# A change to a kernel

A Trainium2 kernel in Tile. Each change is traced through the code before it is run; then its result is given, and at the end why.

## The inputs

From the reference program:

~~~python
kernel_name = 'mk_seq_preln_d1_jaxref_r8_1a4176'
_drawn_inputs = setup_inputs
def setup_inputs(seed: int=0):
    np.random.seed(seed)
    _w = jnp.asarray
    def _L0_attn_setup():
        import jax, jax.numpy as jnp
        import numpy as np
        NUM_HEADS = 8
        MAXLEN = 256
        NEG = -4294967295.0
        def silu(x):
            return x * jax.nn.sigmoid(x)
        key = jax.random.key(seed)
        ks = jax.random.split(key, 6)
        B, S, D = (4, 256, 128)
        std = 0.02
        return {'x': jax.random.normal(ks[0], (B, S, D), jnp.float32), 'Wq': jax.random.normal(ks[1], (D, D), jnp.float32) * std, 'Wk': jax.random.normal(ks[2], (D, D), jnp.float32) * std, 'Wv': jax.random.normal(ks[3], (D, D), jnp.float32) * std, 'Wu': jax.random.normal(ks[4], (D, D), jnp.float32) * std, 'rel_bias': jax.random.normal(ks[5], (2 * MAXLEN - 1, NUM_HEADS), jnp.float32) * std}
    _L0_attn_in = _L0_attn_setup()
    def _L0_ffn_setup():
        import jax, jax.numpy as jnp
        import numpy as np
        D_MODEL = 128
        HIDDEN = 512
        NUM_EXPERTS = 8
        TOP_K = 2
        key = jax.random.key(seed)
        k_x, k_g, k_in, k_out = jax.random.split(key, 4)
        bound_in = 1.0 / HIDDEN
        bound_out = 1.0 / D_MODEL
        x = jax.random.normal(k_x, (2, 256, D_MODEL), dtype=jnp.float32)
        w_gate = jax.random.uniform(k_g, (NUM_EXPERTS, D_MODEL), dtype=jnp.float32, minval=-D_MODEL ** (-0.5), maxval=D_MODEL ** (-0.5))
        w_in = jax.random.uniform(k_in, (NUM_EXPERTS, HIDDEN, D_MODEL), dtype=jnp.float32, minval=-bound_in, maxval=bound_in)
        w_out = jax.random.uniform(k_out, (NUM_EXPERTS, D_MODEL, HIDDEN), dtype=jnp.float32, minval=-bound_out, maxval=bound_out)
        return {'x': x, 'w_gate': w_gate, 'w_in': w_in, 'w_out': w_out}
    _L0_ffn_in = _L0_ffn_setup()
    _d = {'L0_attn_x': _L0_attn_in['x'], 'L0_attn_Wq': _L0_attn_in['Wq'], 'L0_attn_Wk': _L0_attn_in['Wk'], 'L0_attn_Wv': _L0_attn_in['Wv'], 'L0_attn_Wu': _L0_attn_in['Wu'], 'L0_attn_rel_bias': _L0_attn_in['rel_bias'], 'L0_ffn_w_gate': _L0_ffn_in['w_gate'], 'L0_ffn_w_in': _L0_ffn_in['w_in'], 'L0_ffn_w_out': _L0_ffn_in['w_out']}
    _x0 = _d['L0_attn_x']
    _d['L0_attn_x'] = jax.random.normal(jax.random.fold_in(jax.random.key(seed), 1), (4, 1024, 128), dtype=_x0.dtype)
    del _x0
    return _d
def setup_inputs(seed=0):
    import zlib
    import numpy as np
    out = dict(_drawn_inputs(seed))
    spreads = {}
    factors = {'L0_attn_Wq': 8.0,
     'L0_attn_Wk': 8.0,
     'L0_attn_Wv': 8.0,
     'L0_attn_Wu': 8.0,
     'L0_attn_rel_bias': 8.0,
     'L0_ffn_w_gate': 200.0,
     'L0_ffn_w_in': 200.0,
     'L0_ffn_w_out': 200.0}
    for name, (base, spread) in spreads.items():
        noise = np.random.default_rng([zlib.crc32(name.encode()), seed]).standard_normal(out[name].shape)
        drawn = base * np.exp(spread * noise) if base else spread * noise
        out[name] = jnp.asarray(drawn.astype(out[name].dtype))
    for name, factor in factors.items():
        out[name] = (out[name] * factor).astype(out[name].dtype)
    return out
~~~

## The kernel

This version passes the check below.

~~~python
from contextlib import ExitStack
import concourse.bass as bass
import concourse.tile as tile
from concourse import mybir
from concourse.masks import make_identity
from concourse._compat import with_exitstack
F32 = mybir.dt.float32
BF16 = mybir.dt.bfloat16
AF = mybir.ActivationFunctionType
ALU = mybir.AluOpType
AX = mybir.AxisListType
PSUM = bass.MemoryType.PSUM
DRAM = bass.MemoryType.DRAM
P = 128
H = 8
HD = 16
NQ = 4
MAXLEN = 256
NEAR = 384
TAB = 512
SB = 512
TPB = SB // P
E = 8
HID = 512
EPS = 1e-5
NEG = -4294967295.0
SCALE = 1.0 / HD**0.5
OFF = -3.0e38
EULER = 2.718281828459045
@with_exitstack
def preln_silu_attention_moe(
    ctx: ExitStack,
    tc: tile.TileContext,
    x: bass.AP,
    wq: bass.AP,
    wk: bass.AP,
    wv: bass.AP,
    wu: bass.AP,
    rel_biasT: bass.AP,
    w_gateT: bass.AP,
    w_in: bass.AP,
    w_outT: bass.AP,
    out: bass.AP,
):
    nc = tc.nc
    B, S, D = x.shape
    NR = rel_biasT.shape[1]
    NT = S // P
    NB = S // SB
    NC = HID // P
    cpool = ctx.enter_context(tc.tile_pool(name="cpool", bufs=1))
    xpool = ctx.enter_context(tc.tile_pool(name="xpool", bufs=B))
    bpool = ctx.enter_context(tc.tile_pool(name="bpool", bufs=2))
    wpool = ctx.enter_context(tc.tile_pool(name="wpool", bufs=3))
    spool = ctx.enter_context(tc.tile_pool(name="spool", bufs=2))
    gpool = ctx.enter_context(tc.tile_pool(name="gpool", bufs=2))
    dpool = ctx.enter_context(tc.tile_pool(name="dram", bufs=1, space=DRAM))
    ps_s = ctx.enter_context(tc.tile_pool(name="ps_s", bufs=1, space=PSUM))
    ps_a = ctx.enter_context(tc.tile_pool(name="ps_a", bufs=1, space=PSUM))
    ps_y = ctx.enter_context(tc.tile_pool(name="ps_y", bufs=1, space=PSUM))
    ps_m = ctx.enter_context(tc.tile_pool(name="ps_m", bufs=2, space=PSUM))
    def misc():
        return ps_m.tile([P, SB], F32, tag="misc", name="misc")
    xs = [xpool.tile([P, NT, D], F32, tag="x", name=f"x{b}") for b in range(B)]
    def load_x(b, blk):
        t0 = blk * TPB
        nc.sync.dma_start(
            xs[b][:, t0 : t0 + TPB, :],
            x[b, blk * SB : (blk + 1) * SB, :].rearrange("(i p) d -> p i d", p=P),
        )
    NPAD = MAXLEN - 1 + TAB
    rb = cpool.tile([H, NPAD], F32, tag="rb", name="rb")
    nc.sync.dma_start(rb[:, NPAD - NR :], rel_biasT)
    load_x(0, 0)
    wcat = cpool.tile([P, 4, D], F32, tag="wcat", name="wcat")
    for i, w in ((1, wk), (0, wq), (2, wv), (3, wu)):
        nc.scalar.dma_start(wcat[:, i, :], w)
    nc.vector.tensor_copy(
        rb[:, : NPAD - NR], rb[:, NPAD - NR : NPAD - NR + 1].to_broadcast([H, NPAD - NR])
    )
    gates_d = dpool.tile([B * NB, E, SB], F32, tag="gates_d", name="gates_d")
    ext = dpool.tile([H, NPAD], F32, tag="ext", name="ext")
    nc.sync.dma_start(ext[:, :], rb)
    load_x(0, 1)
    near = cpool.tile([P, 2, NQ, TAB], F32, tag="near", name="near")
    for par in range(2):
        nc.sync.dma_start(
            near[:, par, :, :],
            bass.AP(
                ext.tensor, ext.offset + par * NPAD, [[1, P], [2 * NPAD, NQ], [1, TAB]]
            ),
        )
    cfar = cpool.tile([P, H], F32, tag="cfar", name="cfar")
    nc.scalar.dma_start(
        cfar, bass.AP(rel_biasT.tensor, rel_biasT.offset, [[0, P], [NR, H]])
    )
    def near_of(k0, par, d0, n):
        a = near[:, par, k0, TAB - 1 - d0 : TAB - d0]
        return bass.AP(a.tensor, a.offset, [list(a.ap[0]), [TAB, 2], [-1, n]])
    wgT = cpool.tile([P, E], F32, tag="wgT", name="wgT")
    nc.scalar.dma_start(wgT, w_gateT)
    experts_in = []
    for e0 in range(0, E, 2):
        if e0 in (0, 4):
            load_x(1, e0 // 4)
        if e0 % 4 == 0:
            room = gpool.tile([P, 2, 2, 2, NC, D], F32, tag="wide", name=f"w_in_out_{e0}")
        both = room[:, e0 // 2 % 2]
        for t, w in zip((both[:, 0], both[:, 1]), (w_in, w_outT)):
            nc.sync.dma_start(t, w[e0 : e0 + 2].rearrange("e (c p) d -> p e c d", p=P))
        experts_in.append(both)
    for n in range(2 * NB, B * NB):
        load_x(n // NB, n % NB)
    ident = cpool.tile([P, P], F32, tag="ident", name="ident")
    make_identity(nc, ident)
    mhalf = cpool.tile([P, TPB], F32, tag="mhalf", name="mhalf")
    nc.gpsimd.memset(mhalf, -0.5)
    wk2 = cpool.tile([P, 2, D], F32, tag="wk2", name="wk2")
    nc.vector.memset(wk2, 0.0)
    for par in range(2):
        nc.vector.tensor_copy(
            wk2[:, par, :].rearrange("p (k q c) -> p k q c", k=NQ, q=2)[:, :, par, :],
            wcat[:, 1, :].rearrange("p (k q c) -> p k q c", k=NQ, q=2)[:, :, par, :],
        )
    vps = [cpool.tile([P, NT, 2, NQ, 2, HD], F32, tag=f"vp{i}", name=f"vp{i}") for i in range(2)]
    euler = cpool.tile([P, TPB], F32, tag="euler", name="euler")
    ones8 = cpool.tile([P, H], BF16, tag="ones8", name="ones8")
    rank = cpool.tile([P, TPB, E], F32, tag="rank", name="rank")
    def constants():
        nc.vector.memset(vps[0], 0.0)
        nc.vector.tensor_scalar(cfar, cfar, SCALE, None, ALU.mult)
        nc.gpsimd.memset(ones8, 1.0)
        nc.gpsimd.affine_select(
            out=ones8, in_=ones8, compare_op=ALU.is_ge, fill=0.0,
            base=0, pattern=[[-HD, H]], channel_multiplier=1,
        )
        nc.gpsimd.affine_select(
            out=ones8, in_=ones8, compare_op=ALU.is_ge, fill=0.0,
            base=HD - 1, pattern=[[HD, H]], channel_multiplier=-1,
        )
        for par in range(2):
            diag = near[:, par, :, TAB - P :]
            nc.gpsimd.affine_select(
                out=diag, in_=diag, compare_op=ALU.is_ge, fill=NEG,
                base=P - 1, pattern=[[0, NQ], [-1, P]], channel_multiplier=-1,
            )
        nc.gpsimd.memset(euler, EULER)
        nc.gpsimd.iota(
            rank, pattern=[[0, TPB], [-1, E]], base=E, channel_multiplier=0,
            allow_small_or_imprecise_dtypes=True,
        )
        nc.vector.memset(vps[1], 0.0)
    wfold = cpool.tile([P, E, D], F32, tag="wfold", name="wfold")
    LATER = True
    def fold():
        for e0, both in zip(range(0, E, 2), experts_in):
            for e in range(2):
                yield 0.9, 0.0, 0.27, not LATER
                pt = misc()
                for c in range(NC):
                    nc.tensor.matmul(
                        pt[:, :D], both[:, 0, e, c, :], both[:, 1, e, c, :],
                        start=(c == 0), stop=(c == NC - 1),
                    )
                nc.scalar.copy(wfold[:, e0 + e, :], pt[:, :D])
    def layernorm_T(src, dst, copy):
        yield 0.0, 1.1, 0.0, LATER
        st = spool.tile([P, TPB, 3], F32, tag="st", name="st")
        for i in range(0, TPB, 2):
            nc.vector.bn_stats(
                st[:, i : i + 2, :].rearrange("p i s -> p (i s)"),
                src[:, i : i + 2, :].rearrange("p i d -> p d i"),
            )
        rs = spool.tile([P, TPB], F32, tag="rs", name="rs")
        nc.vector.tensor_scalar(rs, st[:, :, 2], 1.0 / D, EPS, ALU.mult, ALU.add)
        nm = spool.tile([P, TPB], F32, tag="nm", name="nm")
        nc.vector.tensor_scalar(nm, st[:, :, 1], -1.0, None, ALU.mult)
        rstd = spool.tile([P, TPB], F32, tag="rstd", name="rstd")
        nc.gpsimd.tensor_tensor(rstd, rs, mhalf, ALU.pow)
        xn = spool.tile([P, TPB, D], F32, tag="xn", name="xn")
        for i in range(TPB):
            nc.gpsimd.tensor_scalar(
                xn[:, i, :], src[:, i, :], nm[:, i : i + 1], rstd[:, i : i + 1],
                ALU.add, ALU.mult,
            )
        yield 0.0, 0.0, 0.0, LATER
        on_act = copy == nc.scalar.copy
        yield 0.45, 0.0 if on_act else 0.69, 0.58 if on_act else 0.0, LATER
        pt = misc()
        for i in range(TPB):
            nc.tensor.transpose(pt[:, i * P : (i + 1) * P], xn[:, i, :], ident)
        copy(dst, pt)
    batches = {}
    def prepare(b, blk):
        if blk == 0:
            batches[b] = {
                "qT": bpool.tile([P, S], F32, tag="qT", name=f"qT{b}"),
                "kT": bpool.tile([P, 2, S], F32, tag="kT", name=f"kT{b}"),
                "vu": bpool.tile([P, NT, 2 * D], F32, tag="vu", name=f"vu{b}"),
                "vp": vps[b % 2],
            }
        qT, kT, vu, vp = (batches[b][n] for n in ("qT", "kT", "vu", "vp"))
        t0 = blk * TPB
        s0 = blk * SB
        xnT = spool.tile([P, SB], F32, tag="xnT", name="xnT")
        yield from layernorm_T(xs[b][:, t0 : t0 + TPB, :], xnT, nc.scalar.copy)
        for par in range(2):
            yield 0.86, 0.0, 0.6, par == 0
            pt = misc()
            nc.tensor.matmul(pt, wk2[:, par, :], xnT, start=True, stop=True)
            nc.scalar.activation(kT[:, par, s0 : s0 + SB], pt, AF.Silu)
        yield 0.86, 0.7, 0.6, not LATER
        pt = misc()
        nc.tensor.matmul(pt, wcat[:, 0, :], xnT, start=True, stop=True)
        nc.scalar.activation(qT[:, s0 : s0 + SB], pt, AF.Silu)
        nz = spool.tile([P, 2, SB], BF16, tag="nz", name="nz")
        nc.vector.tensor_scalar(nz, kT[:, :, s0 : s0 + SB], 0.0, None, ALU.not_equal)
        for i0 in range(0, TPB, 2):
            yield 0.9, 0.0, 0.6, i0 == 0
            pt = misc()
            for i in range(i0, i0 + 2):
                nc.tensor.matmul(
                    pt[:, (i - i0) * 2 * D : (i - i0 + 1) * 2 * D],
                    xnT[:, i * P : (i + 1) * P],
                    wcat[:, 2:, :].rearrange("p w d -> p (w d)"),
                    start=True, stop=True,
                )
            nc.scalar.activation(
                vu[:, t0 + i0 : t0 + i0 + 2, :].rearrange("p i d -> p (i d)"), pt, AF.Silu
            )
        yield 0.6, 0.19, 0.0, LATER
        pt = misc()
        for i in range(TPB):
            for par in range(2):
                nc.tensor.matmul(
                    pt[:, i * H : (i + 1) * H], nz[:, par, i * P : (i + 1) * P], ones8,
                    start=(par == 0), stop=(par == 1),
                )
        kmask = spool.tile([P, TPB, H], F32, tag="kmask", name="kmask")
        nc.vector.tensor_scalar(
            kmask.rearrange("p i h -> p (i h)"), pt[:, : TPB * H], 0.0, None, ALU.not_equal
        )
        for par in range(2):
            nc.gpsimd.tensor_tensor(
                vp[:, t0 : t0 + TPB, par, :, par, :],
                vu[:, t0 : t0 + TPB, :D].rearrange("p i (k q c) -> p i k q c", k=NQ, q=2)[
                    :, :, :, par, :
                ],
                kmask.rearrange("p i (k q) -> p i k q", q=2)[:, :, :, par]
                .unsqueeze(3)
                .to_broadcast([P, TPB, NQ, HD]),
                ALU.mult,
            )
    def attend(b, blk):
        qT, kT, vp = (batches[b][n] for n in ("qT", "kT", "vp"))
        q0 = blk * SB
        acc = ps_a.tile([P, SB], F32, tag="av", name="av")
        batches[b]["acc", blk] = acc
        def extent(j):
            lo = max(q0, j * P)
            n = q0 + SB - lo
            d0 = lo - j * P
            return lo, n, d0, n if d0 == 0 else max(0, min(n, NEAR - d0))
        def near_columns(unit):
            return sum(extent(j)[3] for _, j in unit)
        jd = blk * TPB
        by_parity = [
            [[(par, j)] for j in range(jd + 1)] + [[(par, jd + 1), (par, jd + 3)]]
            for par in range(2)
        ]
        units = by_parity[0] + by_parity[1] + [[(0, jd + 2), (1, jd + 2)]]
        far = [u for u in units if near_columns(u) < SB // 2]
        rest = [u for u in units if near_columns(u) >= SB // 2]
        units = []
        while far or rest:
            if far:
                units.append(far.pop(0))
            if rest:
                units.append(rest.pop(0))
        last = units[-1][-1]
        def scores(unit):
            ps = ps_s.tile([P, NQ, SB], F32, tag="sc", name="sc")
            w = wpool.tile([P, NQ, SB], F32, tag="w", name="w")
            parts = []
            c = 0
            for par, j in unit:
                lo, n, d0, nn = extent(j)
                for k in range(NQ):
                    nc.tensor.matmul(
                        ps[:, k, c : c + n],
                        kT[k * 32 : (k + 1) * 32, par, j * P : (j + 1) * P],
                        qT[k * 32 : (k + 1) * 32, lo : lo + n],
                        start=True, stop=True,
                    )
                parts.append((par, j, c, n, d0, nn))
                c += n
            for par, j, c, n, d0, nn in parts:
                if nn < n:
                    for k in range(NQ):
                        h = 2 * k + par
                        nc.scalar.activation(
                            w[:, k, c + nn : c + n], ps[:, k, c + nn : c + n], AF.Silu,
                            bias=cfar[:, h : h + 1], scale=SCALE,
                        )
            for k0 in range(0, NQ, 2):
                c1 = 0
                for par, j, c, n, d0, nn in parts:
                    if nn:
                        nc.vector.tensor_tensor(
                            w[:, k0 : k0 + 2, c : c + nn],
                            ps[:, k0 : k0 + 2, c : c + nn],
                            near_of(k0, par, d0, nn),
                            ALU.add,
                        )
                        c1 = c + nn
                if c1:
                    nc.scalar.activation(
                        w[:, k0 : k0 + 2, :c1], w[:, k0 : k0 + 2, :c1], AF.Silu, scale=SCALE
                    )
            return parts, w
        def weigh(parts, w):
            for par, j, c, n, _, _ in parts:
                for k in range(NQ):
                    nc.tensor.matmul(
                        acc[k * 32 : (k + 1) * 32, SB - n :],
                        vp[:, j, par, k, :, :].rearrange("p q c -> p (q c)"),
                        w[:, k, c : c + n],
                        start=((par, j) == (0, 0)), stop=((par, j) == last),
                    )
        def load(unit):
            dve = act = 0.0
            for _, j in unit:
                _, n, _, nn = extent(j)
                if nn:
                    dve += 2 * (0.16 + 0.00208 * nn)
                    act += 2 * (0.1 + 0.0019 * nn)
                if nn < n:
                    act += 4 * (0.12 + 0.00095 * (n - nn))
            return dve, act
        return units, scores, weigh, load
    def weighed(b, blk):
        av_sb = spool.tile([P, SB], F32, tag="av_sb", name="av_sb")
        nc.scalar.copy(av_sb, batches[b]["acc", blk])
        closing[blk].add(finish(b, blk, av_sb))
    def finish(b, blk, av_sb):
        vu = batches[b]["vu"]
        t0 = blk * TPB
        yield 0.45, 0.69, 0.0, LATER
        pt = misc()
        for i in range(TPB):
            nc.tensor.transpose(pt[:, i * P : (i + 1) * P], av_sb[:, i * P : (i + 1) * P], ident)
        at = spool.tile([P, TPB, D], F32, tag="at", name="at")
        nc.vector.tensor_tensor(
            at, pt.rearrange("p (i d) -> p i d", d=D), vu[:, t0 : t0 + TPB, D:], ALU.mult
        )
        nc.gpsimd.tensor_tensor(
            xs[b][:, t0 : t0 + TPB, :], at, xs[b][:, t0 : t0 + TPB, :], ALU.add
        )
        yield from route(b, blk)
    def route(b, blk):
        x2 = xs[b]
        t0 = blk * TPB
        xT = spool.tile([P, SB], F32, tag="x2T", name="x2T")
        yield from layernorm_T(x2[:, t0 : t0 + TPB, :], xT, nc.vector.tensor_copy)
        yield 1.0, 0.19, 0.0, LATER
        pt = misc()
        for i in range(TPB):
            nc.tensor.matmul(
                pt[:, i * E : (i + 1) * E], xT[:, i * P : (i + 1) * P], wgT,
                start=True, stop=True,
            )
        lg = spool.tile([P, TPB, E], F32, tag="lg", name="lg")
        nc.vector.tensor_copy(lg.rearrange("p i e -> p (i e)"), pt[:, : TPB * E])
        def small(tag):
            return spool.tile([P, TPB], F32, tag=tag, name=tag)
        def eight(tag):
            return spool.tile([P, TPB, E], F32, tag=tag, name=tag)
        def wide(t):
            return t.unsqueeze(2).to_broadcast([P, TPB, E])
        def first_of_largest(v, k):
            m = small(f"m{k}")
            nc.vector.tensor_reduce(m, v, AX.X, ALU.max)
            oh = eight(f"oh{k}")
            nc.vector.tensor_tensor(oh, v, wide(m), ALU.is_equal)
            nc.vector.tensor_tensor(oh, oh, rank, ALU.mult)
            top = small(f"top{k}")
            nc.vector.tensor_reduce(top, oh, AX.X, ALU.max)
            nc.vector.tensor_tensor(oh, oh, wide(top), ALU.is_equal)
            return m, oh
        yield 0.0, 1.0, 0.0, LATER
        m1, oh1 = first_of_largest(lg, 1)
        yield 0.0, 1.6, 0.0, not LATER
        rest = eight("rest")
        nc.vector.scalar_tensor_tensor(rest, oh1, OFF, lg, ALU.mult, ALU.add)
        m2, oh2 = first_of_largest(rest, 2)
        d = small("d")
        nc.vector.tensor_tensor(d, m2, m1, ALU.subtract)
        ex = small("ex")
        nc.gpsimd.tensor_tensor(ex, euler, d, ALU.pow)
        yield 0.0, 0.0, 0.0, LATER
        yield 0.0, 1.0, 0.0, LATER
        den = small("den")
        nc.vector.tensor_scalar(den, ex, 1.0, None, ALU.add)
        g1 = small("g1")
        nc.vector.reciprocal(g1, den)
        g2 = small("g2")
        nc.vector.tensor_tensor(g2, ex, g1, ALU.mult)
        nc.vector.tensor_tensor(oh1, oh1, wide(g1), ALU.mult)
        nc.vector.tensor_tensor(oh2, oh2, wide(g2), ALU.mult)
        gates = eight("gates")
        nc.vector.tensor_tensor(gates, oh1, oh2, ALU.add)
        if (b, blk) == (B - 1, NB - 1):
            after.add(experts_at_once(b, blk, xT, gates))
            return
        yield 0.45, 0.0, 0.57, LATER
        pt = misc()
        for i in range(TPB):
            nc.tensor.transpose(pt[:E, i * P : (i + 1) * P], gates[:, i, :], ident)
        gT = spool.tile([E, SB], F32, tag="gT", name="gT")
        nc.scalar.copy(gT, pt[:E, :])
        nc.sync.dma_start(gates_d[b * NB + blk], gT)
        wide_g = gpool.tile([P, E, SB], F32, tag="wide", name="gated")
        nc.sync.dma_start(
            wide_g.rearrange("p e s -> p (e s)"),
            gates_d[b * NB + blk].rearrange("e s -> (e s)").partition_broadcast(P),
        )
        issued = slots_open
        while slots_open < issued + 4:
            yield 0.0, 0.0, 0.0, LATER
        twice = xT.unsqueeze(1).to_broadcast([P, 2, SB])
        for e0 in (0, 2):
            yield 0.0, 1.15, 0.0, e0 > 0
            for eng, e in ((nc.vector, e0), (nc.gpsimd, e0 + 4)):
                eng.tensor_tensor(wide_g[:, e : e + 2, :], wide_g[:, e : e + 2, :], twice, ALU.mult)
        yield 0.0, 0.0, 0.0, LATER
        after.add(experts(b, blk, wide_g))
    def experts(b, blk, gated):
        t0 = blk * TPB
        pt = ps_y.tile([P, SB], F32, tag="y", name="py")
        for i in range(TPB):
            for e0 in range(0, E, 4):
                yield 0.87, 0.0, 0.0, not LATER
                for e in range(e0, e0 + 4):
                    nc.tensor.matmul(
                        pt[:, i * D : (i + 1) * D],
                        gated[:, e, i * P : (i + 1) * P], wfold[:, e, :],
                        start=(e == 0), stop=(e == E - 1),
                    )
        yield 0.0, 0.69, 0.0, LATER
        y = spool.tile([P, TPB, D], F32, tag="y", name="y")
        nc.vector.tensor_tensor(
            y, pt.rearrange("p (i d) -> p i d", d=D), xs[b][:, t0 : t0 + TPB, :], ALU.add
        )
        store(b, blk, y)
    def experts_at_once(b, blk, xT, gates):
        t0 = blk * TPB
        EH = SB // D
        y = spool.tile([P, TPB, D], F32, tag="y", name="y")
        for i in (0, 2, 1, 3):
            if i >= 2:
                gy = spool.tile([P, E, D], F32, tag="gy", name="gy")
            for e0 in range(0, E, EH):
                yield 0.86, 0.69, 0.0, not LATER
                pt = misc()
                nc.tensor.matmul(
                    pt, xT[:, i * P : (i + 1) * P],
                    wfold[:, e0 : e0 + EH, :].rearrange("p e d -> p (e d)"),
                    start=True, stop=True,
                )
                for e in range(e0, e0 + EH):
                    one = pt[:, (e - e0) * D : (e - e0 + 1) * D]
                    gate = gates[:, i, e : e + 1]
                    if i < 2:
                        nc.vector.scalar_tensor_tensor(
                            y[:, i, :], one, gate, xs[b][:, t0 + i, :] if e == 0 else y[:, i, :],
                            ALU.mult, ALU.add,
                        )
                    else:
                        nc.scalar.activation(gy[:, e, :], one, AF.Copy, scale=gate)
            if i >= 2:
                eng = nc.gpsimd if i == 2 else nc.vector
                eng.tensor_tensor(gy[:, :4, :], gy[:, :4, :], gy[:, 4:, :], ALU.add)
                eng.tensor_tensor(gy[:, :2, :], gy[:, :2, :], gy[:, 2:4, :], ALU.add)
                eng.tensor_tensor(gy[:, 0, :], gy[:, 0, :], gy[:, 1, :], ALU.add)
                eng.tensor_tensor(y[:, i, :], gy[:, 0, :], xs[b][:, t0 + i, :], ALU.add)
        store(b, blk, y)
    def store(b, blk, y):
        nc.sync.dma_start(
            out[b, blk * SB : (blk + 1) * SB, :].rearrange("(i p) d -> p i d", p=P), y
        )
    class Lane:
        def __init__(self):
            self.parts = []
            self.ahead = None
        def add(self, part):
            self.parts.append(part)
        def peek(self):
            while self.ahead is None and self.parts:
                self.ahead = next(self.parts[0], None)
                if self.ahead is None:
                    self.parts.pop(0)
            return self.ahead
        def run(self):
            self.ahead = next(self.parts[0], None)
            if self.ahead is None:
                self.parts.pop(0)
    closing = [Lane() for _ in range(NB)]
    before, after = Lane(), Lane()
    lanes = [*closing, before, after]
    SIDE = 1.8
    SLOT = 3.7
    left = [0.0, 0.0, 0.0]
    slots_open = 0
    def open_slot(dve, act):
        nonlocal slots_open
        slots_open += 1
        for i, (had, more) in enumerate(zip(left, (SIDE, SLOT - dve, SLOT - act))):
            left[i] = min(had, 1.2) + more
        ran.clear()
    ran = set()
    def side(most=100.0):
        stopped = set()
        while len(stopped) < len(lanes) and most > 0.0:
            for lane in lanes:
                if lane in stopped:
                    continue
                ahead = lane.peek()
                if (
                    ahead is None
                    or (ahead[-1] and lane in ran)
                    or any(t > 0.0 and t > 2.0 * l for t, l in zip(ahead, left))
                ):
                    stopped.add(lane)
                    continue
                for i in range(3):
                    left[i] -= ahead[i]
                most -= ahead[0]
                lane.run()
                ran.add(lane)
                if most <= 0.0:
                    break
    with tc.manual_schedule():
        before.add(prepare(0, 0))
        while before.peek():
            before.run()
            if batches and "ready" not in batches:
                batches["ready"] = True
                constants()
        pending = None
        for b in range(B):
            for blk in range(NB):
                if (b, blk) == (0, 0):
                    before.add(prepare(0, 1))
                    after.add(fold())
                    before.add(prepare(1, 0))
                    before.add(prepare(1, 1))
                elif blk == 0 and b + 1 < B:
                    before.add(prepare(b + 1, 0))
                    before.add(prepare(b + 1, 1))
                units, scores, weigh, load = attend(b, blk)
                for unit in units:
                    now = scores(unit)
                    open_slot(*load(unit))
                    side(0.8)
                    if pending:
                        pending[0](*pending[1:])
                        if pending[0] is not weigh:
                            weighed(*pending_of)
                    pending = (weigh, *now)
                    side()
                pending_of = b, blk
                if (b, blk) == (0, 0):
                    while before.peek() and len(before.parts) > 2:
                        before.run()
                elif blk == NB - 1:
                    while before.peek():
                        before.run()
        pending[0](*pending[1:])
        slots_open = float("inf")
        for lane in lanes:
            while lane.peek():
                lane.run()
        weighed(B - 1, NB - 1)
        for lane in lanes:
            while lane.peek():
                lane.run()
_INS = [
    "L0_attn_x", "L0_attn_Wq", "L0_attn_Wk", "L0_attn_Wv", "L0_attn_Wu", "L0_attn_rel_bias",
    "L0_ffn_w_gate", "L0_ffn_w_in", "L0_ffn_w_out",
]
def kernel(**inputs):
    import numpy as np
    import concourse.bacc as bacc
    from concourse.bass_utils import run_bass_kernel_spmd
    nc = bacc.Bacc("TRN2", target_bir_lowering=False, num_devices=1)
    arrays, args = {}, []
    for name in _INS:
        a = np.asarray(inputs[name])
        if name == "L0_ffn_w_gate":
            a = a.T
        elif name == "L0_attn_rel_bias":
            a = a[::-1].T
        elif name == "L0_ffn_w_out":
            a = a.transpose(0, 2, 1)
        a = np.ascontiguousarray(a)
        arrays[f"in_{name}"] = a
        args.append(
            nc.dram_tensor(f"in_{name}", a.shape, mybir.dt.from_np(a.dtype), kind="ExternalInput").ap()
        )
    shape = inputs["L0_attn_x"].shape
    args.append(nc.dram_tensor("out_0", shape, F32, kind="ExternalOutput").ap())
    with tile.TileContext(nc) as tc:
        preln_silu_attention_moe(tc, *args)
    r = run_bass_kernel_spmd(nc, [arrays], core_ids=[0])
    return r.results[0]["out_0"]
~~~

## The check

Each version is built for the chip and then run in the instruction-level simulator with its race detector on. The run must end, and the outputs must be finite and agree with the reference within bounds. A version can fail by a data race, a semaphore race, a deadlock, NaN or inf, wrong values, a read of memory that it has not written, or a refusal by the build. The simulator fills memory that was never written with NaN and refuses most reads of bytes that still belong to an earlier tile. Tile gives a tile its slot at its first write; tiles of one tag take their slots in the order in which the code first writes them, while other ready work may be reordered; a deadlock over slots is found when the kernel is built. The race detector takes semaphore waits and drains, with what follows from them, as order. Queue order serves between TensorE's matmuls and transposes, except in the row-tile case below; on another engine it does not order a compute instruction's write after an earlier compute instruction's read, whatever the distance. It also counts as data races, when nothing orders them, two engines on one PSUM bank and 32-partition quadrant, reads included; two matmuls from different row tiles of one tiling mode into one bank and quadrant; and two Pool instructions in which different Q7 cores both read or both write the same 16 partitions, the cores being counted from each operand's start partition. A wait on an engine's compute instruction covers its earlier compute instructions. Most reads of SBUF or PSUM bytes last written under another tensor's name are refused, padding included.

## Change 1, to the kernel above

~~~diff
--- before.py
+++ after.py
@@ -1,3 +1,4 @@
+from collections import defaultdict
 from contextlib import ExitStack
 import concourse.bass as bass
 import concourse.tile as tile
@@ -57,10 +58,11 @@
     dpool = ctx.enter_context(tc.tile_pool(name="dram", bufs=1, space=DRAM))
     ps_s = ctx.enter_context(tc.tile_pool(name="ps_s", bufs=1, space=PSUM))
     ps_a = ctx.enter_context(tc.tile_pool(name="ps_a", bufs=1, space=PSUM))
-    ps_y = ctx.enter_context(tc.tile_pool(name="ps_y", bufs=1, space=PSUM))
     ps_m = ctx.enter_context(tc.tile_pool(name="ps_m", bufs=2, space=PSUM))
     def misc():
         return ps_m.tile([P, SB], F32, tag="misc", name="misc")
+    RING = 5
+    ring = ps_s.tile([P, RING, SB], F32, tag="ring", name="ring")
     xs = [xpool.tile([P, NT, D], F32, tag="x", name=f"x{b}") for b in range(B)]
     def load_x(b, blk):
         t0 = blk * TPB
@@ -94,9 +96,9 @@
     nc.scalar.dma_start(
         cfar, bass.AP(rel_biasT.tensor, rel_biasT.offset, [[0, P], [NR, H]])
     )
-    def near_of(k0, par, d0, n):
+    def near_of(k0, nk, par, d0, n):
         a = near[:, par, k0, TAB - 1 - d0 : TAB - d0]
-        return bass.AP(a.tensor, a.offset, [list(a.ap[0]), [TAB, 2], [-1, n]])
+        return bass.AP(a.tensor, a.offset, [list(a.ap[0]), [TAB, nk], [-1, n]])
     wgT = cpool.tile([P, E], F32, tag="wgT", name="wgT")
     nc.scalar.dma_start(wgT, w_gateT)
     experts_in = []
@@ -150,12 +152,50 @@
             allow_small_or_imprecise_dtypes=True,
         )
         nc.vector.memset(vps[1], 0.0)
+    MISC = "misc"
+    BLOCKED = []
+    in_wide = 0
+    LAGS = {"PE": 0.3, "DVE": 0.1, "ACT": 0.1, "POOL": 0.1, "DMA": 0.0}
+    class Clock:
+        def __init__(self):
+            self.free = dict.fromkeys(LAGS, 0.0)
+            self.done = defaultdict(float)
+            self.read = defaultdict(float)
+            self.miscs = 0
+        def plan(self, ops, keep=False):
+            free, done, read = dict(self.free), {}, {}
+            named = {MISC: f"{MISC}{self.miscs % 2}"}
+            times = []
+            for eng, us, reads, writes in ops:
+                start = free[eng]
+                for r in reads:
+                    r = named.get(r, r)
+                    start = max(start, done.get(r, self.done[r]))
+                for r in writes:
+                    r = named.get(r, r)
+                    start = max(start, read.get(r, self.read[r]))
+                end = free[eng] = start + us
+                times.append((eng, us, start, end))
+                for r in writes:
+                    done[named.get(r, r)] = end + LAGS[eng]
+                for r in reads:
+                    read[named.get(r, r)] = end + LAGS[eng]
+            if keep:
+                self.free = free
+                self.done.update(done)
+                self.read.update(read)
+                self.miscs += any(MISC in writes for _, _, _, writes in ops)
+            return times
+        def run(self, ops):
+            self.plan(ops, keep=True)
+    clock = Clock()
+    units_begun = 0
+    slots_begun = 0
     wfold = cpool.tile([P, E, D], F32, tag="wfold", name="wfold")
-    LATER = True
     def fold():
         for e0, both in zip(range(0, E, 2), experts_in):
             for e in range(2):
-                yield 0.9, 0.0, 0.27, not LATER
+                yield [("PE", 0.9, (), (MISC,)), ("ACT", 0.27, (MISC,), ("wfold",))]
                 pt = misc()
                 for c in range(NC):
                     nc.tensor.matmul(
@@ -163,8 +203,8 @@
                         start=(c == 0), stop=(c == NC - 1),
                     )
                 nc.scalar.copy(wfold[:, e0 + e, :], pt[:, :D])
-    def layernorm_T(src, dst, copy):
-        yield 0.0, 1.1, 0.0, LATER
+    def layernorm_T(src, dst, eng, has, gives):
+        yield [("DVE", 1.1, (has,), (gives + "st",)), ("POOL", 2.8, (gives + "st",), (gives + "xn",))]
         st = spool.tile([P, TPB, 3], F32, tag="st", name="st")
         for i in range(0, TPB, 2):
             nc.vector.bn_stats(
@@ -183,13 +223,11 @@
                 xn[:, i, :], src[:, i, :], nm[:, i : i + 1], rstd[:, i : i + 1],
                 ALU.add, ALU.mult,
             )
-        yield 0.0, 0.0, 0.0, LATER
-        on_act = copy == nc.scalar.copy
-        yield 0.45, 0.0 if on_act else 0.69, 0.58 if on_act else 0.0, LATER
+        yield [("PE", 0.46, (gives + "xn",), (MISC,)), (eng, 0.68, (MISC,), (gives,))]
         pt = misc()
         for i in range(TPB):
             nc.tensor.transpose(pt[:, i * P : (i + 1) * P], xn[:, i, :], ident)
-        copy(dst, pt)
+        (nc.scalar.copy if eng == "ACT" else nc.vector.tensor_copy)(dst, pt)
     batches = {}
     def prepare(b, blk):
         if blk == 0:
@@ -203,20 +241,24 @@
         t0 = blk * TPB
         s0 = blk * SB
         xnT = spool.tile([P, SB], F32, tag="xnT", name="xnT")
-        yield from layernorm_T(xs[b][:, t0 : t0 + TPB, :], xnT, nc.scalar.copy)
+        at = f"{b} {blk}"
+        yield from layernorm_T(xs[b][:, t0 : t0 + TPB, :], xnT, "ACT", "x" + at, "xnT" + at)
         for par in range(2):
-            yield 0.86, 0.0, 0.6, par == 0
+            yield [("PE", 0.86, ("xnT" + at,), (MISC,)), ("ACT", 0.6, (MISC,), ("kT" + at,))]
             pt = misc()
             nc.tensor.matmul(pt, wk2[:, par, :], xnT, start=True, stop=True)
             nc.scalar.activation(kT[:, par, s0 : s0 + SB], pt, AF.Silu)
-        yield 0.86, 0.7, 0.6, not LATER
+        yield [
+            ("PE", 0.86, ("xnT" + at,), (MISC,)), ("ACT", 0.6, (MISC,), ("qT" + at,)),
+            ("DVE", 0.7, ("kT" + at,), ("nz" + at,)),
+        ]
         pt = misc()
         nc.tensor.matmul(pt, wcat[:, 0, :], xnT, start=True, stop=True)
         nc.scalar.activation(qT[:, s0 : s0 + SB], pt, AF.Silu)
         nz = spool.tile([P, 2, SB], BF16, tag="nz", name="nz")
         nc.vector.tensor_scalar(nz, kT[:, :, s0 : s0 + SB], 0.0, None, ALU.not_equal)
         for i0 in range(0, TPB, 2):
-            yield 0.9, 0.0, 0.6, i0 == 0
+            yield [("PE", 0.88, ("xnT" + at,), (MISC,)), ("ACT", 0.6, (MISC,), ("vu" + at,))]
             pt = misc()
             for i in range(i0, i0 + 2):
                 nc.tensor.matmul(
@@ -228,7 +270,10 @@
             nc.scalar.activation(
                 vu[:, t0 + i0 : t0 + i0 + 2, :].rearrange("p i d -> p (i d)"), pt, AF.Silu
             )
-        yield 0.6, 0.19, 0.0, LATER
+        yield [
+            ("PE", 0.45, ("nz" + at,), (MISC,)), ("DVE", 0.19, (MISC,), ("kmask" + at,)),
+            ("POOL", 1.3, ("kmask" + at, "vu" + at), ("vp" + at,)),
+        ]
         pt = misc()
         for i in range(TPB):
             for par in range(2):
@@ -279,46 +324,58 @@
                 units.append(rest.pop(0))
         last = units[-1][-1]
         def scores(unit):
-            ps = ps_s.tile([P, NQ, SB], F32, tag="sc", name="sc")
             w = wpool.tile([P, NQ, SB], F32, tag="w", name="w")
+            nonlocal units_begun
+            banks = [(units_begun * NQ + k) % RING for k in range(NQ)]
+            name = f"w{units_begun % 3}"
+            units_begun += 1
             parts = []
             c = 0
             for par, j in unit:
                 lo, n, d0, nn = extent(j)
                 for k in range(NQ):
                     nc.tensor.matmul(
-                        ps[:, k, c : c + n],
+                        ring[:, banks[k], c : c + n],
                         kT[k * 32 : (k + 1) * 32, par, j * P : (j + 1) * P],
                         qT[k * 32 : (k + 1) * 32, lo : lo + n],
                         start=True, stop=True,
                     )
                 parts.append((par, j, c, n, d0, nn))
                 c += n
+            ops = [("PE", 0.2 + 0.00168 * c, (), tuple(banks))]
             for par, j, c, n, d0, nn in parts:
                 if nn < n:
                     for k in range(NQ):
                         h = 2 * k + par
                         nc.scalar.activation(
-                            w[:, k, c + nn : c + n], ps[:, k, c + nn : c + n], AF.Silu,
+                            w[:, k, c + nn : c + n], ring[:, banks[k], c + nn : c + n], AF.Silu,
                             bias=cfar[:, h : h + 1], scale=SCALE,
                         )
-            for k0 in range(0, NQ, 2):
+                        ops.append(("ACT", 0.11 + 0.00095 * (n - nn), (banks[k],), (name,)))
+            for k0, nk in ((0, 2), (2, 1), (3, 1)) if banks[1] else ((0, 1), (1, 2), (3, 1)):
                 c1 = 0
                 for par, j, c, n, d0, nn in parts:
                     if nn:
                         nc.vector.tensor_tensor(
-                            w[:, k0 : k0 + 2, c : c + nn],
-                            ps[:, k0 : k0 + 2, c : c + nn],
-                            near_of(k0, par, d0, nn),
+                            w[:, k0 : k0 + nk, c : c + nn],
+                            ring[:, banks[k0] : banks[k0] + nk, c : c + nn],
+                            near_of(k0, nk, par, d0, nn),
                             ALU.add,
                         )
+                        ops.append(
+                            ("DVE", 0.16 + 0.00104 * nk * nn, tuple(banks[k0 : k0 + nk]), (name + "sum",))
+                        )
                         c1 = c + nn
-                if c1:
+                if c1 and k0 + nk in (2, 3, 4) and (k0, nk) != (2, 1):
+                    k1 = 2 if k0 + nk == 4 else 0
                     nc.scalar.activation(
-                        w[:, k0 : k0 + 2, :c1], w[:, k0 : k0 + 2, :c1], AF.Silu, scale=SCALE
+                        w[:, k1 : k1 + 2, :c1], w[:, k1 : k1 + 2, :c1], AF.Silu, scale=SCALE
                     )
-            return parts, w
-        def weigh(parts, w):
+                    ops.append(("ACT", 0.1 + 0.0018 * c1, (name + "sum",), (name,)))
+            clock.run(ops)
+            return parts, w, name
+        def weigh(parts, w, name):
+            clock.run([("PE", 0.95, (name,), ("acc",))])
             for par, j, c, n, _, _ in parts:
                 for k in range(NQ):
                     nc.tensor.matmul(
@@ -327,25 +384,20 @@
                         w[:, k, c : c + n],
                         start=((par, j) == (0, 0)), stop=((par, j) == last),
                     )
-        def load(unit):
-            dve = act = 0.0
-            for _, j in unit:
-                _, n, _, nn = extent(j)
-                if nn:
-                    dve += 2 * (0.16 + 0.00208 * nn)
-                    act += 2 * (0.1 + 0.0019 * nn)
-                if nn < n:
-                    act += 4 * (0.12 + 0.00095 * (n - nn))
-            return dve, act
-        return units, scores, weigh, load
+        return units, scores, weigh, near_columns
     def weighed(b, blk):
         av_sb = spool.tile([P, SB], F32, tag="av_sb", name="av_sb")
         nc.scalar.copy(av_sb, batches[b]["acc", blk])
+        clock.run([("ACT", 0.57, ("acc",), (f"av{b} {blk}",))])
         closing[blk].add(finish(b, blk, av_sb))
     def finish(b, blk, av_sb):
         vu = batches[b]["vu"]
         t0 = blk * TPB
-        yield 0.45, 0.69, 0.0, LATER
+        at_ = f"{b} {blk}"
+        yield [
+            ("PE", 0.46, ("av" + at_,), (MISC,)), ("DVE", 0.69, (MISC,), ("at" + at_,)),
+            ("POOL", 1.3, ("at" + at_,), ("x2" + at_,)),
+        ]
         pt = misc()
         for i in range(TPB):
             nc.tensor.transpose(pt[:, i * P : (i + 1) * P], av_sb[:, i * P : (i + 1) * P], ident)
@@ -358,11 +410,13 @@
         )
         yield from route(b, blk)
     def route(b, blk):
+        nonlocal in_wide
         x2 = xs[b]
         t0 = blk * TPB
         xT = spool.tile([P, SB], F32, tag="x2T", name="x2T")
-        yield from layernorm_T(x2[:, t0 : t0 + TPB, :], xT, nc.vector.tensor_copy)
-        yield 1.0, 0.19, 0.0, LATER
+        at = f"{b} {blk}"
+        yield from layernorm_T(x2[:, t0 : t0 + TPB, :], xT, "DVE", "x2" + at, "x2T" + at)
+        yield [("PE", 0.95, ("x2T" + at,), (MISC,)), ("DVE", 0.19, (MISC,), ("lg" + at,))]
         pt = misc()
         for i in range(TPB):
             nc.tensor.matmul(
@@ -387,9 +441,9 @@
             nc.vector.tensor_reduce(top, oh, AX.X, ALU.max)
             nc.vector.tensor_tensor(oh, oh, wide(top), ALU.is_equal)
             return m, oh
-        yield 0.0, 1.0, 0.0, LATER
+        yield [("DVE", 1.1, ("lg" + at,), ("m1" + at,))]
         m1, oh1 = first_of_largest(lg, 1)
-        yield 0.0, 1.6, 0.0, not LATER
+        yield [("DVE", 1.5, ("m1" + at,), ("m2" + at,)), ("POOL", 1.02, ("m2" + at,), ("ex" + at,))]
         rest = eight("rest")
         nc.vector.scalar_tensor_tensor(rest, oh1, OFF, lg, ALU.mult, ALU.add)
         m2, oh2 = first_of_largest(rest, 2)
@@ -397,8 +451,7 @@
         nc.vector.tensor_tensor(d, m2, m1, ALU.subtract)
         ex = small("ex")
         nc.gpsimd.tensor_tensor(ex, euler, d, ALU.pow)
-        yield 0.0, 0.0, 0.0, LATER
-        yield 0.0, 1.0, 0.0, LATER
+        yield [("DVE", 1.2, ("ex" + at,), ("gates" + at,))]
         den = small("den")
         nc.vector.tensor_scalar(den, ex, 1.0, None, ALU.add)
         g1 = small("g1")
@@ -412,7 +465,13 @@
         if (b, blk) == (B - 1, NB - 1):
             after.add(experts_at_once(b, blk, xT, gates))
             return
-        yield 0.45, 0.0, 0.57, LATER
+        while in_wide == 2:
+            yield BLOCKED
+        in_wide += 1
+        yield [
+            ("PE", 0.46, ("gates" + at,), (MISC,)), ("ACT", 0.57, (MISC,), ("gT" + at,)),
+            ("DMA", 11.0, ("gT" + at,), ("wide" + at,)),
+        ]
         pt = misc()
         for i in range(TPB):
             nc.tensor.transpose(pt[:E, i * P : (i + 1) * P], gates[:, i, :], ident)
@@ -424,33 +483,30 @@
             wide_g.rearrange("p e s -> p (e s)"),
             gates_d[b * NB + blk].rearrange("e s -> (e s)").partition_broadcast(P),
         )
-        issued = slots_open
-        while slots_open < issued + 4:
-            yield 0.0, 0.0, 0.0, LATER
         twice = xT.unsqueeze(1).to_broadcast([P, 2, SB])
         for e0 in (0, 2):
-            yield 0.0, 1.15, 0.0, e0 > 0
+            yield [
+                ("DVE", 1.3, ("wide" + at,), ("gated" + at,)),
+                ("POOL", 2.45, ("wide" + at,), ("gated" + at,)),
+            ]
             for eng, e in ((nc.vector, e0), (nc.gpsimd, e0 + 4)):
                 eng.tensor_tensor(wide_g[:, e : e + 2, :], wide_g[:, e : e + 2, :], twice, ALU.mult)
-        yield 0.0, 0.0, 0.0, LATER
         after.add(experts(b, blk, wide_g))
     def experts(b, blk, gated):
+        nonlocal in_wide
         t0 = blk * TPB
-        pt = ps_y.tile([P, SB], F32, tag="y", name="py")
+        at = f"{b} {blk}"
+        y = spool.tile([P, TPB, D], F32, tag="y", name="y")
         for i in range(TPB):
-            for e0 in range(0, E, 4):
-                yield 0.87, 0.0, 0.0, not LATER
-                for e in range(e0, e0 + 4):
-                    nc.tensor.matmul(
-                        pt[:, i * D : (i + 1) * D],
-                        gated[:, e, i * P : (i + 1) * P], wfold[:, e, :],
-                        start=(e == 0), stop=(e == E - 1),
-                    )
-        yield 0.0, 0.69, 0.0, LATER
-        y = spool.tile([P, TPB, D], F32, tag="y", name="y")
-        nc.vector.tensor_tensor(
-            y, pt.rearrange("p (i d) -> p i d", d=D), xs[b][:, t0 : t0 + TPB, :], ALU.add
-        )
+            yield [("PE", 1.75, ("gated" + at,), (MISC,)), ("DVE", 0.35, (MISC,), ("y" + at,))]
+            pt = misc()
+            for e in range(E):
+                nc.tensor.matmul(
+                    pt[:, :D], gated[:, e, i * P : (i + 1) * P], wfold[:, e, :],
+                    start=(e == 0), stop=(e == E - 1),
+                )
+            nc.vector.tensor_tensor(y[:, i, :], pt[:, :D], xs[b][:, t0 + i, :], ALU.add)
+        in_wide -= 1
         store(b, blk, y)
     def experts_at_once(b, blk, xT, gates):
         t0 = blk * TPB
@@ -460,7 +516,10 @@
             if i >= 2:
                 gy = spool.tile([P, E, D], F32, tag="gy", name="gy")
             for e0 in range(0, E, EH):
-                yield 0.86, 0.69, 0.0, not LATER
+                yield [
+                    ("PE", 0.86, (f"gates{b} {blk}",), (MISC,)),
+                    ("DVE" if i < 2 else "ACT", 1.4 if i < 2 else 1.1, (MISC,), (f"y{b} {blk}",)),
+                ]
                 pt = misc()
                 nc.tensor.matmul(
                     pt, xT[:, i * P : (i + 1) * P],
@@ -492,6 +551,8 @@
         def __init__(self):
             self.parts = []
             self.ahead = None
+            self.head = None
+            self.since = 0
         def add(self, part):
             self.parts.append(part)
         def peek(self):
@@ -499,6 +560,8 @@
                 self.ahead = next(self.parts[0], None)
                 if self.ahead is None:
                     self.parts.pop(0)
+            if self.ahead == BLOCKED:
+                self.run()
             return self.ahead
         def run(self):
             self.ahead = next(self.parts[0], None)
@@ -507,42 +570,51 @@
     closing = [Lane() for _ in range(NB)]
     before, after = Lane(), Lane()
     lanes = [*closing, before, after]
-    SIDE = 1.8
-    SLOT = 3.7
-    left = [0.0, 0.0, 0.0]
-    slots_open = 0
-    def open_slot(dve, act):
-        nonlocal slots_open
-        slots_open += 1
-        for i, (had, more) in enumerate(zip(left, (SIDE, SLOT - dve, SLOT - act))):
-            left[i] = min(had, 1.2) + more
-        ran.clear()
-    ran = set()
-    def side(most=100.0):
-        stopped = set()
-        while len(stopped) < len(lanes) and most > 0.0:
-            for lane in lanes:
-                if lane in stopped:
-                    continue
-                ahead = lane.peek()
-                if (
-                    ahead is None
-                    or (ahead[-1] and lane in ran)
-                    or any(t > 0.0 and t > 2.0 * l for t, l in zip(ahead, left))
-                ):
-                    stopped.add(lane)
-                    continue
-                for i in range(3):
-                    left[i] -= ahead[i]
-                most -= ahead[0]
-                lane.run()
-                ran.add(lane)
-                if most <= 0.0:
+    SIDE = 1.6
+    budget = 0.0
+    def next_needs(ahead):
+        banks, near = ahead
+        begin = max(clock.free["PE"], max(clock.read[k] for k in banks))
+        done = begin + 1.2
+        return begin, {"DVE": done if near else done + 3.0, "ACT": done + 1.2 if near else done}
+    def pick(room, ahead):
+        begin, needs = next_needs(ahead)
+        for lane in lanes:
+            ops = lane.peek()
+            if not ops:
+                continue
+            if lane.head is not ops:
+                lane.head, lane.since = ops, slots_begun
+            late = 0.4 + 0.4 * (slots_begun - lane.since)
+            for first, (eng, us, start, end) in enumerate(clock.plan(ops)):
+                if not first and start > max(clock.free[eng], clock.free["PE"]) + 0.15:
                     break
+                if eng == "PE" and us > room + 0.5:
+                    break
+                if eng in needs and end > needs[eng] + late:
+                    break
+            else:
+                return lane
+        return None
+    def fill(until, ahead):
+        nonlocal budget
+        while clock.free["PE"] + 0.1 < until():
+            lane = pick(until() - clock.free["PE"], ahead)
+            if lane is None:
+                return
+            budget -= step(lane)
+    def step(lane):
+        ops = lane.peek()
+        clock.run(ops)
+        lane.run()
+        return sum(us for eng, us, _, _ in ops if eng == "PE")
+    def soonest(of):
+        ready = [lane for lane in of if lane.peek()]
+        return min(ready, key=lambda lane: clock.plan(lane.peek())[0][2], default=None)
     with tc.manual_schedule():
         before.add(prepare(0, 0))
         while before.peek():
-            before.run()
+            step(before)
             if batches and "ready" not in batches:
                 batches["ready"] = True
                 constants()
@@ -557,33 +629,39 @@
                 elif blk == 0 and b + 1 < B:
                     before.add(prepare(b + 1, 0))
                     before.add(prepare(b + 1, 1))
-                units, scores, weigh, load = attend(b, blk)
-                for unit in units:
+                units, scores, weigh, near_columns = attend(b, blk)
+                def ahead_of(i):
+                    banks = [(units_begun * NQ + k) % RING for k in range(NQ)]
+                    return banks, near_columns(units[min(i, len(units) - 1)]) > 0
+                for i, unit in enumerate(units):
+                    slots_begun += 1
+                    budget = min(budget, 2.0) + SIDE
+                    ahead = ahead_of(i)
+                    fill(lambda: next_needs(ahead)[0], ahead)
                     now = scores(unit)
-                    open_slot(*load(unit))
-                    side(0.8)
+                    ahead = ahead_of(i + 1)
                     if pending:
+                        fill(lambda: clock.done[pending[3]], ahead)
                         pending[0](*pending[1:])
                         if pending[0] is not weigh:
                             weighed(*pending_of)
                     pending = (weigh, *now)
-                    side()
+                    while budget > 0.0:
+                        lane = pick(budget, ahead)
+                        if lane is None:
+                            break
+                        budget -= step(lane)
                 pending_of = b, blk
                 if (b, blk) == (0, 0):
                     while before.peek() and len(before.parts) > 2:
-                        before.run()
+                        step(before)
                 elif blk == NB - 1:
                     while before.peek():
-                        before.run()
+                        step(before)
         pending[0](*pending[1:])
-        slots_open = float("inf")
-        for lane in lanes:
-            while lane.peek():
-                lane.run()
         weighed(B - 1, NB - 1)
-        for lane in lanes:
-            while lane.peek():
-                lane.run()
+        while (lane := soonest(lanes)) is not None:
+            step(lane)
 _INS = [
     "L0_attn_x", "L0_attn_Wq", "L0_attn_Wk", "L0_attn_Wv", "L0_attn_Wu", "L0_attn_rel_bias",
     "L0_ffn_w_gate", "L0_ffn_w_in", "L0_ffn_w_out",
~~~

### Trace

1. Hunks in order.
- Import of `defaultdict`.
- Pool `ps_y` (1 bank) goes; `ring = ps_s.tile([P, RING, SB])` takes 5 banks.
- `near_of` gains `nk`.
- `Clock`, `BLOCKED`, `in_wide` and counters are added; `LATER` goes.
- `fold`, `layernorm_T`, `prepare`, `finish`, `route` yield op lists instead of cost tuples.
- `scores` writes and reads `ring` banks instead of a `sc` tile; `weigh` gains `name`.
- `route` waits on `in_wide` before taking a `wide` tile.
- `experts` accumulates in `misc()` per `i`.
- `Lane.peek` handles `BLOCKED`; `pick`/`fill`/`step`/`soonest` replace `side`/`open_slot`.
- The main loop and the tail are rewritten.

2. PSUM space. `ring` is 5 × 512 × 4 = 10240 bytes per partition, five banks. `ps_a` has one and `ps_m` two: eight banks, exactly the capacity. SBUF tags keep their shapes. Closed.

3. Bank indices. `banks = [(units_begun * NQ + k) % RING ...]`: unit 0 gives 0,1,2,3; unit 1 gives 4,0,1,2; unit 2 gives 3,4,0,1; unit 3 gives 2,3,4,0; unit 4 gives 1,2,3,4; then it repeats. DVE slices `banks[k0] : banks[k0] + nk`, so a pair must not wrap. Only unit 1's pattern has `banks[1] == 0`, which selects `((0,1),(1,2),(3,1))`: banks 4, then 0-1, then 2. The others use `((0,2),(2,1),(3,1))`: 0-1,2,3; 3-4,0,1; 2-3,4,0; 1-2,3,4. No slice leaves the tile.

4. Does the Silu over `w` run after both heads are summed? In the first grouping `(0,2)` gives sum 2, `k1 = 0`; `(2,1)` is excluded; `(3,1)` gives `k1 = 2`, after heads 2 and 3. In the second, `(0,1)` sums to 1 and is skipped; `(1,2)` sums to 3, `k1 = 0`, with heads 0 and 1 written; `(3,1)` gives `k1 = 2`, with head 2 written by the previous group. Each half is activated once. `near_of` with `nk = 1` gives `[TAB, 1]`, matching the `[P, 1, nn]` output. Closed.

5. Row tiles on one bank. Head `k` uses SBUF rows `k * 32`, so it is row tile `k`. Bank 0 is written by row tile 0 in unit 0 and row tile 1 in unit 1. Queue order does not serve across row tiles of one tiling mode in one bank and quadrant, and the Trainium skill's PSUM page says two such writes raise an error. Is there a semaphore path? Every unit's bank is read in full by DVE (`nn` columns) and/or ACT (`c + nn : c + n`). The reader waits on the old matmul, and the new matmul writes the same bank of the same tile, so Tile makes it wait for the reader. The chain old matmul, reader, new matmul is semaphore order. Inside a unit the two parts use the same row tile for a given bank. Closed by those reads.

6. ACT and DVE on one bank. A partly far unit, for example `d0 = 128`, `nn = 256`, has ACT reading columns 256:512 and DVE columns 0:256 of the same bank. Both go through the one tensor `ring`, where Tile serializes same-bank pairs of engines. Closed.

7. `experts` in `misc`. Each step allocates, issues eight matmuls with `start=(e == 0)` into `pt[:, :D]`, and DVE reads that range before the next yield. No `misc` tile lives across a yield, so two slots cannot be held open. All four `y[:, i, :]` slices are written before `store`. DVE takes one PSUM input and one SBUF input, which is legal. Closed.

8. Tag `wide`, two slots: two weight rooms, then gated tiles. `in_wide` counts gated tiles only: could a gated tile be written before the rooms are folded? The first gated tile needs folds 0-3 emitted. Block (0,0) has 5 units. In its first slot the budget is 1.6, and `fold` (PE 0.9) is eligible while `prepare(0,1)`'s layer norm has a DVE end past `needs`. The chain finish, norm, gate, top-2, and then an 11 µs DMA, starts only in block (0,1). The multiplications' first op must start within 0.15 of the clock, so they are emitted several slots later. Folds come well before by this estimate, although it is not a hard guard. A waiting load sits on the sync queue and leaves PE free to fold. Later tiles: `in_wide -= 1` follows the last expert matmuls, so a third gated tile is emitted only after an earlier one's reads. Closed, with a small residue.

9. Can `BLOCKED` hang? `peek` reruns the lane while `self.ahead == BLOCKED`; the generator yields it again or goes on. `after` never blocks and alone decrements. At the tail `soonest` ignores blocked lanes; `after` is chosen while one blocks, and the next pass re-peeks. It returns None only once all lanes are empty. Closed.

10. `if not first and start > ...`: `first` is the index, so the test applies to the first op only. A PE transpose waits for `xn` in the model; later ops are limited only through `needs`, relaxed by `late`, which grows 0.4 per slot. No lane starves permanently.

11. Emission hazard: `fill` before the pending `weigh`. At `(b, 0)`, `prepare(b+1, 0)` is queued and writes `vps[(b+1) % 2]`, which the pending `weigh` of `(b-1, 1)` still reads. A write emitted first would give wrong values if it covered the rows of `vp` that the pending `weigh` reads. The write is the eighth step of `prepare`, behind DVE 1.1 plus Pool 2.8, then 0.46 + 3×0.86 + 2×0.88 of PE. The fill windows of one slot span a few µs, and the transpose step may not start before `xn` is done. The eighth step is out of reach. Closed.

12. Other slots. `vu(b+2)` needs `finish(b, 1)` emitted; `finish` leads the lane order and its first step costs DVE 0.69, against five preceding steps in `prepare`. `av_sb` has two slots, and lanes would have to fall two batches behind; side PE work is about 29 µs per batch against 18 × 1.6 = 28.8 plus fills. `xn` is shared by three lanes with two slots; a third writer would wait on Pool for PE transposes that do not depend on it. `x2T` and `gates` have one holder per closing lane. No cycle found.

13. Names. `pending[3]` is `name`; `nonlocal units_begun` precedes its use; `budget`, `in_wide`, `slots_begun` exist in the enclosing function; no `LATER`, `slots_open` or `side` call remains. In the tail, `weighed(B - 1, NB - 1)` follows the last `weigh`, and the first-in-first-out lanes keep `fold` before every use of `wfold`.

14. Weighing. Riskiest is the reuse of ring banks by a different row tile, closed by the full read of each bank between the writes. The residue is emission order over `wide`, `vu` and `xn` slots, decided by a deterministic cost model that appears to leave margin. A pass is expected; a slot deadlock is the main alternative.

Verdict before the run: it passes the check (chance of passing: 80 in 100).

### Result

The version passed the check.

## Why change 1 passed

A near version deadlocked:

~~~text
DeadlockException: Deadlock detected!
Tile gated_1987 (needed by I-1988, InstDMACopy from kernel.py::476) is waiting for a slot of tag 'wide' of pool 'gpool' (bufs=2); all of that tag's slots are held by gated_1371, gated_1927.
If the tiles on a line above must be live at the same time, raise bufs= for their tag or give some of them another tag.
  line 680, in kernel: with tile.TileContext(nc) as tc:
~~~

From that version to this one:

~~~diff
--- before.py
+++ after.py
@@ -154,4 +154,6 @@
         nc.vector.memset(vps[1], 0.0)
     MISC = "misc"
+    BLOCKED = []
+    in_wide = 0
     LAGS = {"PE": 0.3, "DVE": 0.1, "ACT": 0.1, "POOL": 0.1, "DMA": 0.0}
     class Clock:
@@ -409,4 +411,5 @@
         yield from route(b, blk)
     def route(b, blk):
+        nonlocal in_wide
         x2 = xs[b]
         t0 = blk * TPB
@@ -463,4 +466,7 @@
             after.add(experts_at_once(b, blk, xT, gates))
             return
+        while in_wide == 2:
+            yield BLOCKED
+        in_wide += 1
         yield [
             ("PE", 0.46, ("gates" + at,), (MISC,)), ("ACT", 0.57, (MISC,), ("gT" + at,)),
@@ -488,4 +494,5 @@
         after.add(experts(b, blk, wide_g))
     def experts(b, blk, gated):
+        nonlocal in_wide
         t0 = blk * TPB
         at = f"{b} {blk}"
@@ -500,4 +507,5 @@
                 )
             nc.vector.tensor_tensor(y[:, i, :], pt[:, :D], xs[b][:, t0 + i, :], ALU.add)
+        in_wide -= 1
         store(b, blk, y)
     def experts_at_once(b, blk, xT, gates):
@@ -553,4 +561,6 @@
                 if self.ahead is None:
                     self.parts.pop(0)
+            if self.ahead == BLOCKED:
+                self.run()
             return self.ahead
         def run(self):
@@ -572,5 +582,5 @@
         for lane in lanes:
             ops = lane.peek()
-            if ops is None:
+            if not ops:
                 continue
             if lane.head is not ops:
~~~

The `wide` tag of `gpool` has `bufs=2`, and every block but the last takes a gated tile there. The closing lanes fill tiles and the separate `after` lane emits the matmuls that read them, so the emission order is chosen by `pick` from modelled times. A third gated tile whose first write, the load into `wide_g`, is emitted before an older tile's last matmuls would need a slot whose release lies further on in the code.

The near version, without the counter, met that: `gated_1987` waits while `gated_1371` and `gated_1927` hold both slots. The holders' remaining readers coming later in the code is likely; the message does not list them.

Here `while in_wide == 2: yield BLOCKED` stands before the tile. `in_wide -= 1` comes only after the fourth group of expert matmuls and its DVE add have been emitted. At most two gated tiles are therefore open in the code. `peek` retries a blocked lane and `if not ops` makes `pick` pass it over, so `after`, which never blocks, can go on.

The counter does not cover the two weight rooms under the same tag. They rest on the folds being emitted early enough, which the pass shows for this order only. The deciding rule, two slots for the tag, is in the code and the message. The first kernel has no counter: its slot budgets set that order, likely what protected it.

On a chip. No chip run of this version is shown, and a pass in the simulator leaves that open.

The trace in hindsight. The forecast was right. Step 8 decided it: `in_wide -= 1` follows the last expert matmuls, so a third gated tile comes only after an earlier one's reads. Step 9 rightly showed that blocking cannot stall the lanes. Step 12 overstates one margin: a third `av_sb` is written two blocks after the first, so a lane need fall only one batch behind, not two. Step 8's "leaves PE free to fold" was a guess about a load that waits for a slot; the near run shows such a wait can end the build. Recounted: 5 and 13 units, so 18 × 1.6 = 28.8; side PE work 2 × 14.58 = 29.16 per batch. The result settles the doubts over the rooms, `vu`, `av_sb` and `xn` for this order, not as guarantees.

To carry over. When one emission lane fills tiles of a tag and another emits their last reads, check that something counts the open tiles against `bufs` before the next first write, and that the releasing lane can still advance while the filling lane is held.
